# A change to a kernel

A Trainium2 kernel in raw Bass. Each change is traced through the code before it is run; then its result is given, and at the end why.

## The inputs

From the reference program:

~~~python
kernel_name = 'mk_xattn_ffn_d2_seqx_r4_53aaa3'
~~~

The reference program's inputs, by name, type and shape:

~~~text
x: float32 [4, 512, 256]
ctx_1024: float32 [4, 64, 256]
mask_1x1xSxS2_ik1: int32 [1, 1, 512, 64]
L0_xattn_tab_g: float32 [256]
L0_xattn_tab_b: float32 [256]
L0_xattn_vid_g: float32 [256]
L0_xattn_vid_b: float32 [256]
L0_xattn_Wq: float32 [256, 768]
L0_xattn_Wk: float32 [256, 768]
L0_xattn_Wv: float32 [256, 768]
L0_xattn_q_g: float32 [768]
L0_xattn_q_b: float32 [768]
L0_xattn_k_g: float32 [768]
L0_xattn_k_b: float32 [768]
L0_xattn_Wo: float32 [768, 256]
L0_xattn_bo: float32 [256]
L0_ffn_w1_w: float32 [1024, 256]
L0_ffn_w1_s: float32 [1024]
L0_ffn_w2_w: float32 [1024, 256]
L0_ffn_w2_s: float32 [1024]
L0_ffn_h1_w: float32 [1024, 1024]
L0_ffn_h1_s: float32 [1024]
L0_ffn_h2_w: float32 [1024, 1024]
L0_ffn_h2_s: float32 [1024]
L0_ffn_w3_w: float32 [256, 1024]
L0_ffn_w3_s: float32 [256]
L1_xattn_Wq: float32 [256, 256]
L1_xattn_bq: float32 [256]
L1_xattn_Wk: float32 [256, 256]
L1_xattn_bk: float32 [256]
L1_xattn_Wv: float32 [256, 256]
L1_xattn_bv: float32 [256]
L1_xattn_Wo: float32 [256, 256]
L1_xattn_bo: float32 [256]
L1_ffn_gate_w: float32 [256, 8]
L1_ffn_gate_b: float32 [8]
L1_ffn_w1: float32 [8, 256, 1024]
L1_ffn_b1: float32 [8, 1024]
L1_ffn_w2: float32 [8, 1024, 256]
L1_ffn_b2: float32 [8, 256]
~~~

## The kernel

This version passes the check below. Parts that the changes do not touch are left out, as marked.

~~~python
from contextlib import ExitStack
import numpy as np
import concourse.bass as bass
from concourse import mybir
F32 = mybir.dt.float32
F32R = mybir.dt.float32r
BF16 = mybir.dt.bfloat16
I32 = mybir.dt.int32
U32 = mybir.dt.uint32
ALU = mybir.AluOpType
ACT = mybir.ActivationFunctionType
AX = mybir.AxisListType
P = 128
B, S, D = 4, 512, 256
KEYS = 64
ROWS = B * KEYS
TT = S // P
# ... lines 18 to 26 left out
NG1 = H1 // G1
PAIRS1 = H1 // 2
HALF1 = G1 // 2
HID = 1024
KH = HID // P
E = 8
# ... lines 33 to 56 left out
def after(eng, sem, turn, per_turn, n):
    eng.wait_ge(sem, turn * per_turn + (n + 1))
class Order:
    def __init__(self, eng, sem, turn=None, per_turn=0):
        self.eng, self.sem, self.turn, self.per_turn, self.n = eng, sem, turn, per_turn, 0
    def mark(self, ins):
        ins.then_inc(self.sem, 1)
        self.n += 1
    def join(self):
        if self.turn is None:
            self.eng.wait_ge(self.sem, self.n)
        else:
            after(self.eng, self.sem, self.turn, self.per_turn, self.n)
# ... lines 70 to 74 left out
def build(nc, x, ctxt, mask, cols_d, rows_d, const_d, wk0_d, wv0_d, wq0_d, wo0_d, wk1_d, wv1_d, wq1_d, wo1_d,
          fw1_d, fw2_d, fh1_d, fh2_d, fw3_d, gate_w_d, ew1_d, ew2_d, eb2_d, rows_d2, ffn_copy, out):
    top = ExitStack()
    with top:
# ... lines 79 to 81 left out
        def sem(name):
            return top.enter_context(nc.semaphore(name))
        x_res = at("x_res", [P, NT, D], 0)
# ... lines 85 to 98 left out
        k1T = at("k1T", [P, NG1, ROWS], 27)
# ... lines 100 to 102 left out
        gate_w = at("gate_w", [P, KD, E], 37.0625)
# ... lines 104 to 149 left out
        k1_blocks = at("k1_blocks", [P, 2, NG1, HALF1, KEYS], 185.5)
# ... lines 151 to 155 left out
        xn_e = at("xn_e", [P, NT, D], 134.5)
        hT = at("hT", [P, 2, KH, P], 173.5)
        g_xT = at("g_xT", [P, TT, KD, P], 173.5)
# ... lines 159 to 197 left out
        ps = top.enter_context(nc.psum_tensor("ps", [P, 8, 512], F32))
        def con(name, n):
            return const[:, CONST_AT[name]:CONST_AT[name] + n]
# ... lines 201 to 207 left out
        ld_small, ld_kv, ld_x, ld_attn, ld_ffn, ld_h2 = (sem(n) for n in (
            "ld_small", "ld_kv", "ld_x", "ld_attn", "ld_ffn", "ld_h2"))
        ffn_copied = sem("ffn_copied")
        loop_sems = []
        def loop_sem(name):
            loop_sems.append(sem(name))
# ... lines 214 to 221 left out
        shift_own, shift_ready = sem("shift_own"), sem("shift_ready")
        f_tp_full, f_x_hi, f_x_lo, f_mm_full, f_act_out, f_up_taken, f_split, f_y_taken, f_var, f_norm, f_dve = (
            loop_sem("f_" + n) for n in ("tp_full", "x_hi", "x_lo", "mm_full", "act_out", "up_taken", "split",
                                         "y_taken", "var", "norm", "dve"))
        f_bits_sum, f_bits_or, f_checked = (sem("f_" + n) for n in ("bits_sum", "bits_or", "checked"))
        f_check_own = [sem(f"f_check_own{c}") for c in range(2)]
        e_tp_full, e_xT, e_up_full, e_h, e_down_full, e_sum, e_y_out = (
            sem("e_" + n) for n in ("tp_full", "xT", "up_full", "h", "down_full", "sum", "y_out"))
        ld_ew, rows_stored = sem("ld_ew"), sem("rows_stored")
        e_stored, e_gathered, e_w1, e_b2 = (
            [sem(f"e_{n}{u}") for u in range(TURN)] for n in ("stored", "gathered", "w1", "b2"))
# ... lines 233 to 243 left out
        def center_scale(dst, src, i):
            return nc.vector.tensor_scalar(dst, src, mean_var[:, i, 0:1], rstd[:, i:i + 1], ALU.subtract, ALU.mult)
# ... lines 246 to 268 left out
        def take_bits(dve, c, bank):
            dve.wait_ge(f_bits_sum, c + 1)
            nc.vector.tensor_copy(inexact[:, c:c + 1], ps[:, bank, 0:1]).then_inc(f_checked, 1)
        def normalise(pool, dst, batch, done, done_turn, per_turn, first, src=x_res):
# ... lines 273 to 279 left out
            pool.tensor_tensor(dst, dst, wide(rstd_all[:, bass.ts(batch, TT)]), ALU.mult).then_inc(done, 1)
        p_var, p_rstd, p_cnorm, p_knorm, p_pe, p_act, p_v1, p_dve = (sem("p_" + n) for n in (
            "var", "rstd", "cnorm", "knorm", "pe", "act", "v1", "dve"))
        p_keep, p_fill = (sem("p_" + n) for n in ("keep", "fill"))
        with nc.Block() as block:
            @block.sync
            def _(sp):
                sp.dma_start(c_raw[:], ctxt.rearrange("(r b) k d -> (b k) r d", r=2)).then_inc(ld_small, 16)
                sp.dma_start(const[:], const_d).then_inc(ld_small, 16)
                sp.dma_start(cols[:], cols_d).then_inc(ld_small, 16)
                sp.dma_start(rows[:], rows_d.partition_broadcast(P)).then_inc(ld_small, 16)
                for dst, src in ((wv0, wv0_d), (wk0, wk0_d), (wk1, wk1_d), (wv1, wv1_d)):
                    sp.dma_start(dst[:], src).then_inc(ld_kv, 16)
                sp.dma_start(mask_i[:], mask.rearrange("a b (j p) k -> p (a b j) k", p=P)).then_inc(ld_kv, 16)
                sp.dma_start(x_res[:], x_tiles).then_inc(ld_x, 16)
                for dst, src in ((wq0, wq0_d), (wo0, wo0_d), (wq1, wq1_d), (wo1, wo1_d), (gate_w, gate_w_d)):
                    sp.dma_start(dst[:], src).then_inc(ld_attn, 16)
                for dst, src in zip(ffn_copy, (fw1_d, fw2_d, fh1_d, fw3_d, fh2_d)):
                    sp.dma_start(dst, src).then_inc(ffn_copied, 16)
# ... lines 299 to 318 left out
            def _(dve):
# ... lines 320 to 328 left out
                for i in range(2):
                    center_scale(ctx_norm[:, i, :], c_raw[:, i, :], NT + i).then_inc(p_cnorm, 1)
# ... lines 331 to 333 left out
                for r in range(2):
                    half = slice(r * KEYS, (r + 1) * KEYS)
                    nc.vector.tensor_copy(each_key[half], ident[half, half].unsqueeze(1).broadcast_to(
                        [KEYS, G1, KEYS])).then_inc(p_keep, 1)
                def x_moments(src, first, n):
# ... lines 339 to 344 left out
                    add_eps(first, n).then_inc(p_var, 1)
# ... lines 346 to 423 left out
            def _(act):
                for n, (bank, one, two) in enumerate(((0, kvT, kvT2), (2, cT, cT2))):
                    for k in range(KD):
# ... lines 427 to 429 left out
                        nc.scalar.activation(one[:, k, :], src, ACT.Identity, **how).then_inc(p_act, 1)
# ... lines 431 to 447 left out
        def residual_tile(dve, order, turn, j, full, taken, var, kept, norm, bank, tmp, new, scale=None,
# ... lines 449 to 451 left out
            if scale is None and bias is None:
# ... lines 453 to 456 left out
                nc.vector.tensor_tensor(new[:, j % 2, :], x_tile, ps[:, bank, 0:D], ALU.add).then_inc(taken, 1)
# ... lines 458 to 462 left out
            nc.vector.tensor_tensor(tmp[:, j % 2, :], ps[:, bank, 0:D], by, op).then_inc(taken, 1)
# ... lines 464 to 470 left out
        def keep_tile(pool, turn, j, var, kept, new):
            after(pool, var, turn, TT, j + 1)
            pool.tensor_copy(x_res[:, bass.ts(turn * TT + j, 1), :], new[:, j % 2:j % 2 + 1, :]).then_inc(kept, 1)
# ... lines 474 to 478 left out
        with nc.Block() as block:
            @block.sync
            def _(sp):
                sp.wait_ge(ffn_copied, 16 * 5)
                for dst, src in zip((fw1, fw2, fh1, fw3), ffn_copy):
                    sp.dma_start(dst[:], src).then_inc(ld_ffn, 16)
            @block.gpsimd
            def _(pool):
# ... lines 487 to 490 left out
                def keys(b):
                    after(pool, a_s_full, b, TT, 0)
                    for h in range(2):
                        half = slice(h * DH0, (h + 1) * DH0)
                        after(pool, a_keys, b, 2, h)
                        pool.tensor_copy(k0_blocks[half, :, half], k0T[half, :, bass.ts(b, KEYS)])\
                            .then_inc(a_keys, 1)
                    after(pool, a_keys, b, 2, 2)
# ... lines 499 to 511 left out
                def divide(b, j):
                    after(pool, a_inv, b, TT, j + 1)
                    heads = a_tok[:, j, :].rearrange("p (n k) -> p n k", k=KEYS)
# ... lines 515 to 545 left out
            def _(pe):
# ... lines 547 to 556 left out
                def project(b, j):
                    after(pe, *((a_s_taken, b, TT, j - 1) if j < 2 else (a_q_taken, b, TT, j - 1)))
                    for h in range(2):
                        for k in range(KD):
                            ins = nc.tensor.matmul(ps[:, 2 + 2 * (j % 2) + h, 0:HALF], a_xT[:, k, j * P:(j + 1) * P],
                                                   wq0[:, k, h * HALF:(h + 1) * HALF],
                                                   start=(k == 0), stop=(k == KD - 1))
                    ins.then_inc(a_q_full, 1)
# ... lines 565 to 575 left out
                def probabilities(b):
                    after(pe, a_prob, b, TT, TT)
                    for g in range(PAIRS):
                        if g >= 2:
                            after(pe, a_pT_out, b, PAIRS, g - 1)
                        pair_columns(a_tok, g, a_pT_full)
                def scores(b, j):
                    if j == 0:
                        after(pe, a_qT_even, b, PAIRS // 2, PAIRS // 2)
                        after(pe, a_qT_odd, b, PAIRS // 2, PAIRS // 2)
                        after(pe, a_keys, b, 2, 2)
                    if j >= 2:
                        after(pe, a_s_taken, b, TT, j - 1)
                    for g in range(PAIRS):
                        ins = nc.tensor.matmul(ps[:, 2 + 2 * (j % 2) + g // 3, (g % 3) * P:(g % 3 + 1) * P],
                                               a_feat[:, g, j * P:(j + 1) * P], k0_blocks[:, g, :],
                                               start=True, stop=True)
                    ins.then_inc(a_s_full, 1)
                def heads(b):
                    after(pe, a_wo_taken, b, TT, 0)
                    after(pe, a_values, b, 2, 2)
                    for g in range(PAIRS):
                        after(pe, a_pT_out, b, PAIRS, g + 1)
                        if g >= 2:
                            after(pe, a_pv_out, b, PAIRS, g - 1)
                        nc.tensor.matmul(ps[:, 6 + g % 2, :], v0_blocks[:, g, :], a_pT[:, g, :],
                                         start=True, stop=True).then_inc(a_pv_full, 1)
# ... lines 603 to 610 left out
                def turn(b, first=False, last=False):
                    scores(b, 0)
                    for j in range(TT):
                        if j + 1 < TT:
                            scores(b, j + 1)
                        if not first:
                            output(b - 1, j)
                    if not last:
                        columns(b + 1)
                        project(b + 1, 0)
                        project(b + 1, 1)
                    probabilities(b)
                    if not last:
                        project(b + 1, 2)
                        project(b + 1, 3)
                    heads(b)
# ... lines 627 to 630 left out
                for j in range(TT):
                    project(0, j)
                queries(0)
                turn(0, first=True)
# ... lines 635 to 641 left out
            def _(act):
                def project(b):
                    for k in range(KD):
                        after(act, a_x_full, b, KD, k + 1)
                        nc.scalar.activation(a_xT[:, k, :], ps[:, k, :], ACT.Identity, scale=col("vid_g", k),
                                             bias=col("vid_b", k)).then_inc(a_x_out, 1)
                def queries(b):
                    for g in range(0, PAIRS, 2):
                        after(act, a_qT_full, b, PAIRS, g + 1)
                        nc.scalar.activation(a_feat[:, g, :], ps[:, g % 2, :], ACT.Identity,
                                             scale=scaled[:, g:g + 1], bias=scaled[:, PAIRS + g:PAIRS + g + 1])\
                            .then_inc(a_qT_even, 1)
                def turn(b, last=False):
# ... lines 655 to 657 left out
                    if not last:
                        project(b + 1)
                    for g in range(PAIRS):
                        after(act, a_pT_full, b, PAIRS, g + 1)
                        nc.scalar.activation(a_pT[:, g, :], ps[:, g % 2, :], ACT.Identity).then_inc(a_pT_out, 1)
                    for g in range(PAIRS):
                        after(act, a_pv_full, b, PAIRS, g + 1)
                        nc.scalar.activation(a_pT[:, g, :], ps[:, 6 + g % 2, :], ACT.Identity)\
# ... lines 666 to 668 left out
                project(0)
# ... lines 670 to 674 left out
            def _(dve):
                def queries(b):
# ... lines 677 to 681 left out
                    for j in range(TT):
# ... lines 683 to 686 left out
                        center_scale(a_q[:, j, :].rearrange("p (h n) -> p h n", h=2),
                                     ps[:, 2 + 2 * (j % 2):4 + 2 * (j % 2), 0:HALF], TT + j)\
                            .then_inc(a_q_taken, 1)
                    for g in range(1, PAIRS, 2):
                        after(dve, a_qT_full, b, PAIRS, g + 1)
                        nc.vector.tensor_scalar(a_feat[:, g, :], ps[:, g % 2, :], scaled[:, g:g + 1],
                                                scaled[:, PAIRS + g:PAIRS + g + 1], ALU.mult, ALU.add)\
                            .then_inc(a_qT_odd, 1)
                    order.end()
                def turn(b, first=False, last=False):
                    order = Order(dve, a_s_dve, b, 3 * TT)
                    def subtract_max(j):
                        after(dve, a_s_full, b, TT, j + 1)
                        top_ = head_max[:, j, 0:H0]
                        banks = ps[:, 2 + 2 * (j % 2):4 + 2 * (j % 2), 0:HALF].rearrange(
                            "p h (n k) -> p h n k", k=KEYS)
                        order.step(nc.vector.tensor_reduce(top_.rearrange("p (h n) -> p h n", h=2), banks, AX.X,
                                                           ALU.max))
                        for h in range(2):
                            ins = nc.vector.tensor_tensor(
                                a_tok[:, j, h * HALF:(h + 1) * HALF].rearrange("p (n k) -> p n k", k=KEYS),
                                banks[:, h], top_[:, h * HP:(h + 1) * HP].unsqueeze(2).broadcast_to([P, HP, KEYS]),
# ... lines 709 to 712 left out
                    def invert_sum(j):
                        after(dve, a_exp, b, TT, j + 1)
                        sums = head_sum[:, j, 0:H0]
                        order.step(nc.vector.tensor_reduce(
                            sums, a_tok[:, j, :].rearrange("p (n k) -> p n k", k=KEYS), AX.X, ALU.add))
                        nc.vector.reciprocal(sums, sums).then_inc(a_inv, 1)
                    rest = None if first else Order(dve, a_r_dve, b - 1, 3 * TT)
                    subtract_max(0)
                    for j in range(TT):
# ... lines 722 to 724 left out
                        if j and not first:
                            residual(rest, b - 1, j - 1)
                    if not first:
                        residual(rest, b - 1, TT - 1)
# ... lines 729 to 732 left out
                def residual(order, b, j):
                    residual_tile(dve, order, b, j, (a_wo_full, TT, 0), a_wo_taken, a_var, a_kept, a_norm,
                                  7 - j % 2, a_tmp, a_new, bias=row("bo0"))
                queries(0)
                turn(0, first=True)
# ... lines 738 to 745 left out
                for j in range(TT):
                    residual(order, B - 1, j)
# ... lines 748 to 762 left out
                after(pe, f_act_out, turn, F_HID, KH + n - 2 * KH + 1)
        F_MM = 4 * KH + TT
        LAST = B - 1
        LATE = 2
        g_act, g_own, hot_ready, expert_ready, token_ready, bf_ready, iota_full, count_full, place_hot, place_full, \
            weight_hot, weight_full, weight_ready, g_sub = (sem(n) for n in (
                "g_act", "g_own", "hot_ready", "expert_ready", "token_ready", "bf_ready", "iota_full", "count_full",
# ... lines 770 to 780 stand in the diff
        def ffn_sync(sp):
            sp.dma_start(fh2[:], ffn_copy[4]).then_inc(ld_h2, 16)
        def ffn_gpsimd(pool):
# ... lines 784 to 789 stand in the diff
                after(pool, f_norm, i, 2, 2)
                pool.tensor_tensor(shift_in[:, tiles], mean_all[:, tiles], rstd_all[:, tiles], ALU.mult)\
                    .then_inc(shift_own, 1)
                pool.wait_ge(shift_own, i + 1)
                pool.tensor_scalar(shift_in[:, tiles], shift_in[:, tiles], -1.0, None, ALU.mult)\
                    .then_inc(shift_ready, 1)
        def ffn_tensor(pe):
# ... lines 797 to 843 left out
            first, second = pe.value_load(inexact[0:1, 0:1]), None
            for i in range(B):
                after(pe, f_x_lo, i, KD, KD)
                for o in range(KH):
                    for n, w in ((2 * o, fw1), (2 * o + 1, fw2)):
                        ring_free(pe, i, n)
                        product(first, ps[:, ring_bank(n), :], w, f_xT, slice(o * P, (o + 1) * P),
                                slice(0, S), f_mm_full)
                for at_, w, src in ((2 * KH, fh1, f_ha), (3 * KH, fh2, f_hb)):
# ... lines 853 to 856 left out
                    flag = first if w is fh1 else second
                    parts = [slice(o * P, (o + 1) * P) for o in range(KH)]
                    ring_free(pe, i, at_)
                    ring_free(pe, i, at_ + 1)
                    two_products(flag, [ps[:, ring_bank(at_ + o), :] for o in range(2)], w, src, parts[0:2],
                                 [slice(0, S)] * 2, f_mm_full,
                                 lambda k: after(pe, f_split, i, F_HID, at_ - 2 * KH + k + 1))
                    for o in range(2, KH):
                        ring_free(pe, i, at_ + o)
                        product(flag, ps[:, ring_bank(at_ + o), :], w, src, parts[o], slice(0, S), f_mm_full)
                        if w is fh2 and i == LAST and o == 3:
                            after(pe, f_in, B, 2, 2)
                            attn1_columns(pe, 0)
                        if w is fh2 and i == LAST and o == 5:
# ... lines 871 to 876 left out
                two_products(first, [ps[:, ring_bank(4 * KH + j), 0:D] for j in range(2)], fw3, f_ha,
                             [slice(0, D)] * 2, tokens[0:2], f_mm_full,
                             lambda k: after(pe, f_split, i, F_HID, 2 * KH + k + 1), swap=True)
                for j in range(2, TT):
                    ring_free(pe, i, 4 * KH + j)
                    product(first, ps[:, ring_bank(4 * KH + j), 0:D], fw3, f_ha, slice(0, D), tokens[j],
                            f_mm_full, swap=True)
        def ffn_scalar(act):
            for i in range(B):
                for m in range(F_HID):
                    o = m % KH
                    n = 2 * o if m < KH else m + KH
                    after(act, f_mm_full, i, F_MM, n + 1)
# ... lines 890 to 893 left out
                    if i == LAST and m == 2 * KH + 3:
                        attn1_columns_out(act, 0)
                    if i == LAST and m == 2 * KH + 5:
                        attn1_queries_out(act, 0)
        def ffn_vector(dve):
# ... lines 899 to 906 left out
            for i in range(B):
                order = Order(dve, f_dve, i, F_HID + 3 * TT)
                for m in range(F_HID):
                    o = m % KH
                    raw = f_raw[:, m % 3, :]
                    if m < KH:
                        after(dve, f_mm_full, i, F_MM, 2 * o + 2)
                        after(dve, f_act_out, i, F_HID, m + 1)
                        nc.vector.scalar_tensor_tensor(raw, ps[:, ring_bank(2 * o + 1), :], col("w2_s", o), raw,
                                                       ALU.mult, ALU.mult).then_inc(f_up_taken, 1)
# ... lines 917 to 930 left out
                for j in range(TT):
                    after(dve, f_mm_full, i, F_MM, 4 * KH + j + 1)
                    x_tile = x_res[:, i * TT + j, :]
                    nc.vector.tensor_tensor(f_tmp[:, j % 2, :], ps[:, ring_bank(4 * KH + j), 0:D], row("s3"), ALU.mult)\
# ... lines 935 to 942 left out
        def attn1_columns(pe, b):
            if b:
                pe.wait_ge(c_z, TT * b)
            if b >= 3:
                pe.wait_ge(c_pv_out, NG1 * (b - 2))
# ... lines 948 to 951 left out
        def attn1_queries(pe, b):
            pe.wait_ge(c_x_out, KD * (b + 1))
            for o in range(NG1):
# ... lines 955 to 958 left out
        def attn1_columns_out(act, b):
            for k in range(KD):
                act.wait_ge(c_x_full, KD * b + k + 1)
                nc.scalar.activation(first_or(c_xT, b)[:, k, :], ps[:, k, :], ACT.Identity).then_inc(c_x_out, 1)
        def attn1_queries_out(act, b):
            for o in range(NG1):
                act.wait_ge(c_q_full, NG1 * b + o + 1)
                nc.scalar.activation(first_or(c_qT, b)[:, o, :], ps[:, o, :], ACT.Identity, scale=DH1 ** -0.5,
                                     bias=scaled[:, 2 * PAIRS + o:2 * PAIRS + o + 1]).then_inc(c_q_out, 1)
        def attn1_sync(sp):
            sp.wait_ge(c_s_full, TT)
            sp.dma_start(ew2[:], ew2_d.rearrange("e p k n -> p e k n")).then_inc(ld_ew, 16)
            rows_at = rows_d2.rearrange("(t p) d -> p t d", p=P)
            for b in range(B):
# ... lines 973 to 991 stand in the diff
                if b >= 2:
                    pool.wait_ge(c_pv_full, NG1 * (b - 1))
                for o in range(NG1):
                    pool.tensor_tensor(v1_blocks[:, b % 2, o * TT:(o + 1) * TT, :],
                                       v1[:, b, o * P:(o + 1) * P].rearrange("p (q c) -> p q c", c=2 * DH1),
                                       con("vmask", 2 * DH1).unsqueeze(1).broadcast_to([P, TT, 2 * DH1]), ALU.mult)\
                        .then_inc(c_values, 1)
            def add_bias(b):
                if b:
                    pool.wait_ge(c_z, TT * b)
                tiles = x_res[:, b * TT:(b + 1) * TT, :]
                pool.tensor_tensor(tiles, tiles, row("bo1").unsqueeze(1).broadcast_to([P, TT, D]), ALU.add)\
                    .then_inc(c_bo, 1)
            def divide(b, j):
                pool.wait_ge(c_inv, TT * b + j + 1)
                p = c_tok[b % 2][:, j]
                pool.tensor_tensor(p, p, head_sum[:, j, :].unsqueeze(2).broadcast_to([P, H1, KEYS]), ALU.mult)\
                    .then_inc(c_prob, 1)
            def rows_scale(b):
                tiles = slice(b * TT, (b + 1) * TT)
                pool.wait_ge(c_var, TT * (b + 1))
                rstd_pow(b * TT, TT).then_inc(c_norm, 1)
                pool.wait_ge(c_norm, b + 1)
                pool.tensor_tensor(shift_out[:, tiles], mean_var[:, tiles, 0], rstd[:, tiles], ALU.mult)\
# ... lines 1016 to 1025 stand in the diff
                    divide(b, j)
                if b >= 2:
                    rows_scale(b - 2)
            rows_scale(B - 2)
            for j in range(TT):
                pool.wait_ge(c_var, TT * LAST + j + 1)
                rstd_pow(TT * LAST + j).then_inc(c_norm, 1)
        def attn1_tensor(pe):
            def scores(b, j):
                n = b * TT + j
                if j == 0:
                    pe.wait_ge(c_q_out, NG1 * (b + 1))
                    pe.wait_ge(c_keys, NG1 * (b + 1))
                if n == 0:
                    after(pe, f_act_out, LAST, F_HID, F_HID)
                if n == 1:
                    after(pe, f_y_taken, LAST, TT, TT - 1 + 2)
                if n >= 2:
                    pe.wait_ge(c_sub, n - 1)
                halves = [(ps[:, 2 + 2 * (j % 2) + r, :], slice(r * KEYS, (r + 1) * KEYS)) for r in range(2)]
                for o in range(NG1):
                    for bank, half in halves:
                        nc.tensor.matmul(bank[:, o * D:(o + 1) * D], first_or(c_qT, b)[half, o, j * P:(j + 1) * P],
                                         k1_blocks[half, b % 2, o].rearrange("p g k -> p (g k)"),
                                         start=(o == 0), stop=False)
                for bank, half in halves:
                    ins = nc.tensor.matmul(bank, fillT[half, j * P:(j + 1) * P],
                                           each_key[half].rearrange("p g k -> p (g k)"), start=False, stop=True)
                ins.then_inc(c_s_full, 1)
            def probabilities(b, first, n):
                if first == 0:
# ... lines 1057 to 1064 stand in the diff
                    for j in range(TT):
                        ins = nc.tensor.transpose(ps[:, m % 2, j * P:(j + 1) * P],
                                                  c_tok[b % 2][:, j, 2 * m:2 * m + 2, :].rearrange("p a k -> p (a k)"),
                                                  ident)
                    ins.then_inc(c_pT_full, 1)
            def heads(b):
                pe.wait_ge(c_values, NG1 * (b + 1))
                pe.wait_ge(c_pT_even, PAIR_EVEN * (b + 1))
                pe.wait_ge(c_pT_odd, PAIR_EVEN * (b + 1))
                for o in range(NG1):
                    for q in range(TT):
                        ins = nc.tensor.matmul(ps[q * 2 * DH1:(q + 1) * 2 * DH1, o, :],
                                               v1_blocks[:, b % 2, o * TT + q, :],
                                               c_pT[:, q // 2 * TT + 2 * o + q % 2, :], start=True, stop=True)
                    ins.then_inc(c_pv_full, 1)
            def project(b, j):
                n = b * TT + j
                if j == 0:
                    pe.wait_ge(c_pv_out, NG1 * (b + 1))
                if n >= 2:
                    pe.wait_ge(c_wo_taken, n - 1)
                for o in range(NG1):
# ... lines 1087 to 1112 stand in the diff
                    ins = nc.tensor.transpose(ps[:, 2 + j % 2, k * P:(k + 1) * P],
                                              xn_e[:, TT * LAST + j, k * P:(k + 1) * P], ident)
                ins.then_inc(g_tp, 1)
            def last_gate_logits(j):
                pe.wait_ge(g_out, 2 * LAST + j + 1)
                for k in range(KD):
# ... lines 1119 to 1128 stand in the diff
                    project(b - 2, 0)
# ... lines 1130 to 1145 stand in the diff
                    project(b - 2, 2)
                if b >= 1:
                    probabilities(b - 1, 4, 2)
                if b >= 2:
                    project(b - 2, 3)
# ... lines 1151 to 1162 stand in the diff
                    last_gate_logits(j - 1)
            last_gate_logits(TT - 1)
        def attn1_scalar(act):
            def exponential(b, j):
                act.wait_ge(c_sub, TT * b + j + 1)
                nc.scalar.activation(c_tok[b % 2][:, j], c_tok[b % 2][:, j], ACT.Exp).then_inc(c_exp, 1)
            def rows_in(b):
                act.wait_ge(shift_ready, b + 1)
                act.wait_ge(c_x_full, KD * b)
                for j in range(TT):
# ... lines 1173 to 1187 stand in the diff
                    nc.scalar.activation(c_pT[:, m, :], ps[:, m % 2, :], ACT.Identity)\
                        .then_inc(c_pT_odd if m % 2 else c_pT_even, 1)
            def heads(b):
# ... lines 1191 to 1230 stand in the diff
                nc.scalar.activation(g_xT[:, j].rearrange("p k n -> p (k n)"), ps[:, 2 + j % 2, 0:D],
                                     ACT.Identity).then_inc(g_out, 1)
        def attn1_vector(dve):
            s_order = Order(dve, c_s_own)
            r_order = Order(dve, c_r_own)
            def subtract_max(b, j):
                dve.wait_ge(c_s_full, TT * b + j + 1)
                if b >= 2:
                    dve.wait_ge(c_pT_full, PAIRS1 * (b - 1))
                logits = ps[:, 2 + 2 * (j % 2):4 + 2 * (j % 2), :].rearrange("p o (g k) -> p (o g) k", k=KEYS)
                top_ = head_max[:, j, :]
                s_order.step(nc.vector.tensor_reduce(top_, logits, AX.X, ALU.max))
                nc.vector.tensor_tensor(c_tok[b % 2][:, j], logits, top_.unsqueeze(2).broadcast_to([P, H1, KEYS]),
                                        ALU.subtract).then_inc(c_sub, 1)
# ... lines 1245 to 1251 left out
            def residual(b, j):
                n = b * TT + j
                dve.wait_ge(c_wo_full, n + 1)
                if j == 0:
                    dve.wait_ge(c_bo, b + 1)
                x_tile = x_res[:, n, :]
                nc.vector.tensor_tensor(x_tile, x_tile, ps[:, 7 - j % 2, 0:D], ALU.add).then_inc(c_wo_taken, 1)
                dve.wait_ge(c_wo_taken, n + 1)
                moments(r_order, n, [x_tile])
                add_eps(n).then_inc(c_var, 1)
# ... lines 1262 to 1269 stand in the diff
                    row("gate_b", E).unsqueeze(1).broadcast_to([P, TT, E]), ALU.add).then_inc(g_logits, 1)
            def last_probabilities(m):
                dve.wait_ge(c_pT_full, PAIRS1 * LAST + m + 1)
                dve.wait_ge(c_pv_full, NG1 * LAST)
                nc.vector.tensor_copy(c_pT[:, m, :], ps[:, m % 2, :]).then_inc(c_pT_odd, 1)
            for b in range(B):
                subtract_max(b, 0)
                subtract_max(b, 1)
                if b >= 2:
                    residual(b - 2, 0)
                invert_sum(b, 0)
# ... lines 1281 to 1315 stand in the diff
                u = t % TURN
                e = sp.value_load(expert[0:1, t:t + 1], min_val=0, max_val=E - 1)
                if t >= TURN:
                    sp.wait_ge(e_h, 2 * (t - TURN + 1))
                sp.dma_start(ew1[u][:], ew1_d[bass.ts(e, 1)].rearrange("a p n -> p (a n)")).then_inc(e_w1[u], 16)
                if t >= TURN:
                    sp.wait_ge(e_sum, t - TURN + 1)
                else:
                    sp.wait_ge(rows_stored, 16 * 2 * B)
                sp.dma_start(eb2[:, u, :], eb2_d[bass.ts(e, 1), :].broadcast_to([P, D])).then_inc(e_b2[u], 16)
# ... lines 1326 to 1350 left out
        def moe_tensor(pe):
# ... lines 1352 to 1359 left out
            def up(t):
# ... lines 1361 to 1363 left out
                for h in range(2):
                    if t >= 2:
                        pe.wait_ge(e_h, 2 * (t - 2) + h + 1)
                    for q in range(4):
                        for k in range(KD):
                            at_ = k * HID + (4 * h + q) * P
                            ins = nc.tensor.matmul(ps[:, 2 + 2 * (t % 2) + h, q * P:(q + 1) * P],
                                                   ew1[u][:, at_:at_ + P], xsT[:, t % 2, k, :],
# ... lines 1372 to 1384 left out
            nc.tensor.matmul(ps[:, 5, 0:P], con("ones", P), con("before", P), start=True, stop=True)\
# ... lines 1386 to 1431 left out
        def moe_vector(dve):
            order = Order(dve, g_own)
            def spread(ap, n=E):
                return ap.unsqueeze(2).broadcast_to([P, NT, n])
            nc.vector.tensor_copy(g_before[:], con("before", P))
            nc.vector.tensor_copy(g_ones[:], con("ones", P)).then_inc(bf_ready, 1)
            for run in g_run:
                order.mark(nc.vector.memset(run[:, 0:NT, :], 0.0))
            for first in g_first:
                order.mark(nc.vector.memset(first[:, 0:E], 0.0))
            dve.wait_ge(iota_full, 1)
            order.mark(nc.vector.tensor_copy(g_iota[:], ps[:, 5, 0:P]))
            dve.wait_ge(g_logits, B)
            order.step(nc.vector.tensor_reduce(g_max[:], g_e[:], AX.X, ALU.max))
            order.step(nc.vector.tensor_tensor(g_eq[:], g_e[:], spread(g_max[:]), ALU.is_equal))
            order.step(nc.vector.tensor_tensor(
                g_eq[:], g_eq[:], con("down", E).unsqueeze(1).broadcast_to([P, NT, E]), ALU.mult))
# ... lines 1449 to 1460 left out
            order.step(nc.vector.tensor_tensor(
                g_cmp[:], run[:, 2 * NT - 1, :].unsqueeze(2).broadcast_to([P, E, NT]),
                con("full", NT).unsqueeze(1).broadcast_to([P, E, NT]), ALU.is_gt))
# ... lines 1464 to 1470 left out
            first = g_first[now]
            order.step(nc.vector.tensor_scalar(g_base[:], first[:, E - 1:2 * E - 1], float(P), None, ALU.mult))
            order.step(nc.vector.tensor_tensor(g_slot[:], run[:, NT - 1:2 * NT - 1, :],
                                               g_base[:].unsqueeze(1).broadcast_to([P, NT, E]), ALU.add))
# ... lines 1475 to 1478 left out
            order.step(nc.vector.tensor_tensor(g_slot[:], g_slot[:], g_hot[:], ALU.mult))
# ... lines 1480 to 1503 left out
            nc.vector.scalar_tensor_tensor(token_in[:], g_places[:, 2, :], float(P), g_places[:, 1, :],
                                           ALU.mult, ALU.add).then_inc(token_ready, 1)
# ... lines 1506 to 1533 left out
            for t in range(MT):
# ... lines 1535 to 1545 left out
                nc.vector.scalar_tensor_tensor(ys[:, u, :], ys[:, u, :], weight[:, t:t + 1], xs[:, u, D:2 * D],
                                               ALU.mult, ALU.add).then_inc(e_y_out, 1)
# ... lines 1548 to 1629 left out
~~~

## The check

Each version is built for the chip and then run in the instruction-level simulator with its race detector on. The run must end, and the outputs must be finite and agree with the reference within bounds. A version can fail by a data race, a semaphore race, a deadlock, NaN or inf, wrong values, a read of memory that it has not written, or a refusal by the build. The simulator fills memory that was never written with NaN and refuses most reads of bytes that still belong to an earlier tile.

## Change 1, to the kernel above

~~~diff
--- before.py
+++ after.py
@@ -770,11 +770,11 @@
                 "place_hot", "place_full", "weight_hot", "weight_full", "weight_ready", "g_sub"))
         c_z, c_x_full, c_x_out, c_q_full, c_q_out, c_s_full, c_sub, c_exp, c_inv, c_prob, c_pT_full, c_pT_even, c_pT_odd, \
             c_pv_full, c_pv_out, c_wo_full, c_wo_taken, c_keys, c_values, c_bo, c_var, c_norm, c_shift, c_xn, c_s_own, \
-            c_r_own, g_tp, g_out, g_mm, g_logits = (sem(n) for n in (
+            c_r_own, g_tp, g_out, g_mm, g_logits, c_xn_last = (sem(n) for n in (
                 "c_z", "c_x_full", "c_x_out", "c_q_full", "c_q_out", "c_s_full", "c_sub", "c_exp", "c_inv", "c_prob",
                 "c_pT_full", "c_pT_even", "c_pT_odd", "c_pv_full", "c_pv_out", "c_wo_full", "c_wo_taken", "c_keys",
                 "c_values", "c_bo", "c_var", "c_norm", "c_shift", "c_xn", "c_s_own", "c_r_own", "g_tp", "g_out", "g_mm",
-                "g_logits"))
+                "g_logits", "c_xn_last"))
         PAIR_EVEN = PAIRS1 // 2
         def first_or(buffers, b):
             return buffers[0] if b == 0 else buffers[1 + b % (len(buffers) - 1)]
@@ -784,6 +784,9 @@
             for i in range(B):
                 after(pool, f_tp_full, i, KD, KD)
                 normalise(pool, x_in[:], (i + 1) % B, f_in, i + 1, 2, 0)
+                if i == LAST:
+                    attn1_keys(pool, 0)
+                    attn1_keys(pool, 1)
                 after(pool, f_var, i, TT, TT)
                 keep_moments(pool, i, f_norm)
                 tiles = slice(i * TT, (i + 1) * TT)
@@ -973,19 +976,22 @@
                 tiles = slice(b * TT, (b + 1) * TT)
                 sp.wait_ge(c_wo_taken, TT * (b + 1))
                 sp.dma_start(rows_at[:, tiles, D:2 * D], x_res[:, tiles, :]).then_inc(rows_stored, 16)
-                sp.wait_ge(c_xn, TT * (b + 1))
+                if b < LAST:
+                    sp.wait_ge(c_xn, TT * (b + 1))
+                else:
+                    sp.wait_ge(c_xn_last, TT)
                 sp.dma_start(rows_at[:, tiles, 0:D], xn_e[:, tiles, :]).then_inc(rows_stored, 16)
+        def attn1_keys(pool, b):
+            if b == 0:
+                after(pool, f_mm_full, LAST, F_MM, 4 * KH)
+            if b >= 2:
+                pool.wait_ge(c_s_full, TT * (b - 1))
+            for o in range(NG1):
+                pool.tensor_tensor(k1_blocks[:, b % 2, o],
+                                   k1T[:, o, b * KEYS:(b + 1) * KEYS].unsqueeze(1).broadcast_to([P, HALF1, KEYS]),
+                                   con("kmask", HALF1).unsqueeze(2).broadcast_to([P, HALF1, KEYS]), ALU.mult)\
+                    .then_inc(c_keys, 1)
         def attn1_gpsimd(pool):
-            def keys(b):
-                if b == 0:
-                    after(pool, f_mm_full, LAST, F_MM, 4 * KH)
-                if b >= 2:
-                    pool.wait_ge(c_s_full, TT * (b - 1))
-                for o in range(NG1):
-                    pool.tensor_tensor(k1_blocks[:, b % 2, o],
-                                       k1T[:, o, b * KEYS:(b + 1) * KEYS].unsqueeze(1).broadcast_to([P, HALF1, KEYS]),
-                                       con("kmask", HALF1).unsqueeze(2).broadcast_to([P, HALF1, KEYS]), ALU.mult)\
-                        .then_inc(c_keys, 1)
             def values(b):
                 if b == 0:
                     after(pool, f_mm_full, LAST, F_MM, F_MM)
@@ -1016,10 +1022,9 @@
                     .then_inc(c_shift, 1)
                 pool.wait_ge(c_shift, 2 * b + 1)
                 pool.tensor_scalar(shift_out[:, tiles], shift_out[:, tiles], -1.0, None, ALU.mult).then_inc(c_shift, 1)
-            keys(0)
             for b in range(B):
-                if b < LAST:
-                    keys(b + 1)
+                if 1 <= b < LAST:
+                    attn1_keys(pool, b + 1)
                 add_bias(b)
                 values(b)
                 for j in range(TT):
@@ -1057,8 +1062,6 @@
                     pe.wait_ge(c_prob, TT * (b + 1))
                     if b + 2 < B:
                         pe.wait_ge(c_q_out, NG1 * (b + 3))
-                    else:
-                        pe.wait_ge(g_logits, b - 1)
                 for m in range(first, first + n):
                     if m >= 2:
                         pe.wait_ge(c_pT_odd if m % 2 else c_pT_even, b * PAIR_EVEN + m // 2)
@@ -1087,26 +1090,30 @@
                     ins = nc.tensor.matmul(ps[:, 7 - j % 2, 0:D], c_oT[:, o, j * P:(j + 1) * P], wo1[:, o, :],
                                            start=(o == 0), stop=(o == NG1 - 1))
                 ins.then_inc(c_wo_full, 1)
-            def gate_columns(b, bank):
+            def gate_columns(b):
                 pe.wait_ge(c_xn, TT * (b + 1))
-                if b < B - 2:
-                    pe.wait_ge(c_pv_out, NG1 * (b + 2))
+                if b == 0:
+                    pe.wait_ge(c_sub, TT * B)
+                else:
+                    pe.wait_ge(g_out, 2 * b)
                 for h in range(2):
                     for j in range(2):
                         for k in range(KD):
                             at_ = j * D + k * P
-                            ins = nc.tensor.transpose(ps[:, bank + h, at_:at_ + P],
+                            ins = nc.tensor.transpose(ps[:, 2 + h, at_:at_ + P],
                                                       xn_e[:, b * TT + 2 * h + j, k * P:(k + 1) * P], ident)
                     ins.then_inc(g_tp, 1)
-            def gate_logits(b, bank):
+            def gate_logits(b):
                 pe.wait_ge(g_out, 2 * (b + 1))
+                if b >= 2:
+                    pe.wait_ge(g_logits, b - 1)
                 for j in range(TT):
                     for k in range(KD):
-                        ins = nc.tensor.matmul(ps[:, bank, j * E:(j + 1) * E], g_xT[:, j, k, :], gate_w[:, k, :],
+                        ins = nc.tensor.matmul(ps[:, 4 + b % 2, j * E:(j + 1) * E], g_xT[:, j, k, :], gate_w[:, k, :],
                                                start=(k == 0), stop=(k == KD - 1))
                 ins.then_inc(g_mm, 1)
             def last_gate_columns(j):
-                pe.wait_ge(c_xn, TT * LAST + j + 1)
+                pe.wait_ge(c_xn_last, j + 1)
                 if j >= 2:
                     pe.wait_ge(g_out, 2 * LAST + j - 1)
                 for k in range(KD):
@@ -1119,10 +1126,9 @@
                     ins = nc.tensor.matmul(ps[:, 0, j * E:(j + 1) * E], g_xT[:, j, k, :], gate_w[:, k, :],
                                            start=(k == 0), stop=(k == KD - 1))
                 ins.then_inc(g_mm, 1)
-            for b in range(B + 1):
-                if b < B:
-                    scores(b, 0)
-                    scores(b, 1)
+            for b in range(B):
+                scores(b, 0)
+                scores(b, 1)
                 if b < LAST:
                     attn1_columns(pe, b + 1)
                 if b >= 2:
@@ -1130,16 +1136,10 @@
                     project(b - 2, 1)
                 if b < LAST:
                     attn1_queries(pe, b + 1)
-                if b >= 3:
-                    gate_columns(b - 3, 0)
-                if b < B:
-                    scores(b, 2)
-                if b >= 3:
-                    gate_logits(b - 3, 0)
+                scores(b, 2)
                 if b >= 1:
                     probabilities(b - 1, 0, 2)
-                if b < B:
-                    scores(b, 3)
+                scores(b, 3)
                 if b >= 1:
                     probabilities(b - 1, 2, 2)
                 if b >= 2:
@@ -1151,12 +1151,25 @@
                 if b >= 1:
                     probabilities(b - 1, 6, 2)
                     heads(b - 1)
-            gate_columns(B - 2, 4)
+            project(B - 2, 0)
+            project(B - 2, 1)
+            gate_columns(0)
+            probabilities(LAST, 0, 2)
+            gate_logits(0)
+            probabilities(LAST, 2, 2)
+            project(B - 2, 2)
+            probabilities(LAST, 4, 2)
+            project(B - 2, 3)
+            probabilities(LAST, 6, 2)
+            heads(LAST)
+            gate_columns(1)
             project(LAST, 0)
             project(LAST, 1)
-            gate_logits(B - 2, 1)
+            gate_logits(1)
+            gate_columns(2)
             project(LAST, 2)
             project(LAST, 3)
+            gate_logits(2)
             for j in range(TT):
                 last_gate_columns(j)
                 if j:
@@ -1173,15 +1186,13 @@
                     t = b * TT + j
                     nc.scalar.activation(x_in[:, j, :], x_res[:, t, :], ACT.Identity, scale=rstd_all[:, t:t + 1],
                                          bias=shift_in[:, t:t + 1]).then_inc(c_z, 1)
-            def rows_out(b):
+            def rows_out(b, first=0, n=TT):
                 act.wait_ge(c_shift, 2 * (b + 1))
-                for t in range(b * TT, (b + 1) * TT):
+                for t in range(b * TT + first, b * TT + first + n):
                     nc.scalar.activation(xn_e[:, t, :], x_res[:, t, :], ACT.Identity, scale=rstd[:, t:t + 1],
                                          bias=shift_out[:, t:t + 1]).then_inc(c_xn, 1)
             def probabilities(b, first, n):
                 for m in range(first, first + n):
-                    if b == LAST and m % 2:
-                        continue
                     act.wait_ge(c_pT_full, PAIRS1 * b + m + 1)
                     if m == 0 and b:
                         act.wait_ge(c_pv_full, NG1 * b)
@@ -1191,40 +1202,45 @@
                 for o in range(NG1):
                     act.wait_ge(c_pv_full, NG1 * b + o + 1)
                     nc.scalar.activation(c_oT[:, o, :], ps[:, o, :], ACT.Identity).then_inc(c_pv_out, 1)
-            def gate_columns(b, bank):
+            def gate_columns(b):
                 for h in range(2):
                     act.wait_ge(g_tp, 2 * b + h + 1)
                     if b:
                         act.wait_ge(g_mm, b)
                     nc.scalar.activation(g_xT[:, 2 * h:2 * h + 2].rearrange("p j k n -> p (j k n)"),
-                                         ps[:, bank + h, :], ACT.Identity).then_inc(g_out, 1)
+                                         ps[:, 2 + h, :], ACT.Identity).then_inc(g_out, 1)
             rows_in(1)
-            for b in range(B + 1):
+            for b in range(B):
                 if b < LAST:
                     attn1_columns_out(act, b + 1)
-                if b < B:
-                    exponential(b, 0)
-                    exponential(b, 1)
+                exponential(b, 0)
+                exponential(b, 1)
                 if b < LAST:
                     attn1_queries_out(act, b + 1)
-                if b >= 3:
-                    rows_out(b - 3)
-                    gate_columns(b - 3, 0)
                 if b + 2 < B:
                     rows_in(b + 2)
+                if b == LAST:
+                    rows_out(0)
                 if b >= 1:
                     probabilities(b - 1, 0, 2)
-                if b < B:
-                    exponential(b, 2)
+                exponential(b, 2)
                 if b >= 1:
                     probabilities(b - 1, 2, 4)
-                if b < B:
-                    exponential(b, 3)
+                exponential(b, 3)
                 if b >= 1:
                     probabilities(b - 1, 6, 2)
                     heads(b - 1)
-            rows_out(B - 2)
-            gate_columns(B - 2, 4)
+            gate_columns(0)
+            probabilities(LAST, 0, 1)
+            rows_out(1, 0, 2)
+            probabilities(LAST, 2, 1)
+            rows_out(1, 2, 2)
+            probabilities(LAST, 4, 1)
+            probabilities(LAST, 6, 1)
+            gate_columns(1)
+            heads(LAST)
+            rows_out(2)
+            gate_columns(2)
             for j in range(TT):
                 act.wait_ge(g_tp, 2 * LAST + j + 1)
                 act.wait_ge(g_mm, LAST)
@@ -1262,8 +1278,9 @@
             def last_rows_out(j):
                 t = TT * LAST + j
                 dve.wait_ge(c_norm, B - 1 + j + 1)
-                center_scale(xn_e[:, t, :], x_res[:, t, :], t).then_inc(c_xn, 1)
-            def gate_logits(b, bank):
+                center_scale(xn_e[:, t, :], x_res[:, t, :], t).then_inc(c_xn_last, 1)
+            def gate_logits(b):
+                bank = 4 + b % 2 if b < LAST else 0
                 dve.wait_ge(g_mm, b + 1 if b < LAST else LAST + TT)
                 nc.vector.tensor_tensor(
                     g_e[:, b * TT:(b + 1) * TT, :], ps[:, bank, 0:TT * E].rearrange("p (t e) -> p t e", e=E),
@@ -1281,35 +1298,36 @@
                 subtract_max(b, 2)
                 if b >= 2:
                     residual(b - 2, 1)
-                if b >= 3:
-                    gate_logits(b - 3, 0)
                 invert_sum(b, 1)
                 subtract_max(b, 3)
                 invert_sum(b, 2)
-                if b >= 2:
+                if 2 <= b < LAST:
                     residual(b - 2, 2)
                 invert_sum(b, 3)
+                if b == LAST:
+                    residual(b - 2, 2)
                 if b >= 2:
                     residual(b - 2, 3)
             residual(B - 2, 0)
             residual(B - 2, 1)
-            gate_logits(B - 3, 0)
             last_probabilities(1)
+            gate_logits(0)
             last_probabilities(3)
             residual(B - 2, 2)
             last_probabilities(5)
             residual(B - 2, 3)
             last_probabilities(7)
             residual(LAST, 0)
+            gate_logits(1)
             residual(LAST, 1)
             last_rows_out(0)
-            gate_logits(B - 2, 1)
             residual(LAST, 2)
             last_rows_out(1)
             residual(LAST, 3)
             last_rows_out(2)
+            gate_logits(2)
             last_rows_out(3)
-            gate_logits(LAST, 0)
+            gate_logits(LAST)
         def moe_sync(sp):
             sp.wait_ge(expert_ready, 1)
             for t in range(MT):
~~~

### Trace

1. Hunks in order.
   - A new semaphore `c_xn_last` is added to both the name tuple and the string tuple.
   - `ffn_gpsimd` at `i == LAST` gains `attn1_keys(pool, 0)` and `attn1_keys(pool, 1)`, before the `f_var` wait. They write `k1_blocks` and count `c_keys`.
   - `attn1_sync` waits on `c_xn_last` for b = 3.
   - `keys` becomes the outer function `attn1_keys`. The attention Pool loop calls it only for b = 1, 2.
   - PE `probabilities` loses its `g_logits` wait.
   - PE `gate_columns` is fixed to banks 2, 3, and `gate_logits` to bank 4 + b%2. The waits on `c_sub` and `g_out` in `gate_columns` and the one on `g_logits` in `gate_logits` are new.
   - The PE loop ends at B with an unrolled tail.
   - ACT gets a partial `rows_out`, no odd skip, fixed banks and a new tail.
   - DVE: `last_rows_out` counts `c_xn_last`, `gate_logits` picks its bank, `residual(1, 2)` moves after `invert_sum(3, 3)`, and the tail is reordered.

2. Names. Both tuples gain one entry at the end, so they match. `attn1_keys` is a local of `build`. `ffn_gpsimd` needs it when called, and the functions there are all defined before the code that would call them; the call itself is in left-out lines. Closed as far as printed.

3. Can the early keys deadlock? Pool waits `f_mm_full` for turn 3 at 4*KH = 32. PE reaches product 32 after `after(pe, f_in, B, 2, 2)`, value 10. The `normalise` calls are batch 0 plus four in the loop, 5*2 = 10, and the last sits before the keys on the Pool queue. `attn1_columns(pe, 0)` and the query step need ACT only as printed. `f_var` and `f_norm` of turn 3 concern the y tiles, products 33 to 36. No cycle.

4. Do the early keys overwrite live bytes? `k1_blocks` is 2*2*4*64*4 = 4096 B at 185.5 KiB, up to 189.5. Formerly Pool had also passed `f_var` of turn 3. Now only product 32 guards the write. That wait covers what PE reads up to the `fh2` products, such as `f_hb`. The `at` lines for the f buffers are left out, so whether a buffer used by the y tiles or the third f_ha pass lies there cannot be told. The wait kept in `keys` would fit an overlap with `f_hb`. `hT` ends at 181.5 and `g_xT` at 177.5, both clear of it.

5. `c_keys` counts: keys 0 and 1 give 4; keys(2) waits `c_s_full` 4, keys(3) waits 8. PE `scores(b, 0)` waits 2*(b+1). Slot b%2 is rewritten only after `scores(b-2, 3)`. `add_bias(0)` now follows directly, but Pool has still passed product 32 and `f_var` earlier on its queue. Holds.

6. Is the removed `g_logits` wait in `probabilities` needed? It protected banks 0, 1 from gate work, which no longer uses them until the end. For b = 2 the last contents are `heads(1)`. `project(1, 0)` in trip 3 waits `c_pv_out` 4, before `probabilities(2, 0, 2)`. For b = 3, `project(2, 0)` waits `c_pv_out` 6, again before. Bank reuse from m = 2 waits `c_pT_even` 13 and for m = 3 `c_pT_odd` 13. Closed by the two `project` waits.

7. Banks 2 to 5 after scores. `gate_columns(0)` waits `c_xn` 4 and `c_sub` TT*B = 16, the last DVE reads of all four banks. `gate_columns(1)` waits `g_out` 2 and (2) waits 4, the ACT reads of banks 2, 3. `gate_logits(0)` writes bank 4, (1) bank 5, (2) bank 4 again after `g_logits` 1, the DVE read of batch 0. No two engines meet in a bank.

8. `last_gate_columns(0)` and (1) have no `g_out` wait, yet banks 2, 3 held batch 2. Is that a race? `gate_logits(2)`, before them on PE, waits `g_out` 6. For j = 2 the wait is 7. `last_gate_logits` writes bank 0, last used by `heads(LAST)` and read by ACT; `project(LAST, 0)` waited `c_pv_out` 8. Closed.

9. The iota matmul of `moe_tensor` writes bank 5, which DVE `gate_logits(1)` now reads. PE's `last_gate_columns(0)` waits `c_xn_last` 1. DVE raises it after `gate_logits(1)`, with `residual(LAST, 1)` and its own-semaphore waits between. The Trainium skill's PSUM page calls the VectorE queue strict FIFO, and those waits also separate completions. Closed. Bank 4 of batch 2 is read before `last_rows_out(3)`, awaited by `last_gate_columns(3)`.

10. `g_xT`. ACT batch 1 waits `g_mm` 1, batch 2 waits 2, the last tiles wait 3. `g_mm` totals 3 + 4 = 7 = `LAST + TT`, the DVE wait. `g_tp` is 6 + j + 1 for the last tiles. `g_logits` ends at 4 = B.

11. `c_xn`: ACT counts 4, then 6, 8, then 12. PE waits 4, 8, 12; sync waits the same, then `c_xn_last` 4. With one engine per semaphore, DVE cannot meet an ACT wait. `rows_out(1, 0, 2)` and (1, 2, 2) cover t = 4 to 7. A use of `c_xn` in left-out moe lines cannot be checked.

12. Trip 3 deadlock test. DVE `invert_sum(3, 3)` needs `exponential(3, 3)`, which ACT runs after `probabilities(2, 2, 4)`. PE m = 4, 5 follow `project(1, 2)`, n = 6, waiting `c_wo_taken` 5 = `residual(1, 0)`, already done. `project(1, 3)` waits 6 = `residual(1, 1)`, done. The delayed `residual(1, 2)` gives 7, needed first by `project(2, 0)`. `rows_out(0)` waits `c_shift` 2, from Pool's `rows_scale(0)` at the end of trip 2. No cycle.

13. Tail by engine.
   - PE `gate_columns(0)` leads to ACT `gate_columns(0)`, after `heads(2)`; then `gate_logits(0)` and DVE after `last_probabilities(1)`, whose wait of 26 PE has issued.
   - PE m = 4 needs `c_pT_even` 14, ACT m = 2 after `rows_out(1, 0, 2)`. That needs `c_shift` 4, Pool after `c_var` 8 from `residual(1, 3)`. Done.
   - `project(2, 2)` needs 9 = `residual(2, 0)`; `project(2, 3)` needs 10.
   - ACT `gate_columns(1)` precedes `heads(LAST)`. PE issues `gate_columns(1)` before `project(LAST, 0)`, with `c_xn` 8 from ACT already ahead. No cycle.
   - DVE `gate_logits(1)` needs PE past `project(LAST, 1)`, `c_wo_taken` 12 = `residual(2, 3)`. Done.
   - `gate_columns(2)` needs `c_xn` 12, from `c_shift` 6 and `c_var` 12. `project(LAST, 2)` needs 13 = `residual(LAST, 0)`.
   - `gate_logits(2)` on DVE needs that of PE, which needs `g_logits` 1 and `g_out` 6, both free. `last_rows_out(3)` then releases PE.

14. `c_pT` and `c_oT`. ACT m = 0 of b = 3 waits `c_pv_full` 6, DVE likewise. ACT copies m = 0, 2, 4, 6 and DVE 1, 3, 5, 7, so the dropped odd skip is matched by the n = 1 calls. `c_pT_odd` passes from ACT to DVE after `heads(2)` had waited 12. `heads(LAST)` on ACT writes `c_oT` after `c_pv_full` 7, and PE matmuls complete in order, past `project(2, 3)`.

15. Weighing. Every printed count and bank closes. The riskiest new access is the early write of `k1_blocks`, held by `after(pool, f_mm_full, LAST, F_MM, 4 * KH)`, whose adequacy rests on an unprinted layout. Next comes bank 5 against the iota matmul, closed by `pe.wait_ge(c_xn_last, j + 1)`. The forecast is a pass; a data race from the layout would be the first failure otherwise.

Verdict before the run: it passes the check (chance of passing: 83 in 100).

### Result

The version passed the check. It also gave the right result on a Trainium2 chip.

## Why change 1 passed

A near version failed with a semaphore race:

~~~text
SemaphoreRace: DVE (I-11460) increments semaphore 227:c_xn from 12 to 13 and is not ordered after SP (I-2191)'s wait for it >= 12, which can be met by Activation (I-10123) (incremented it to 9), Activation (I-10124) (incremented it to 10), Activation (I-10125) (incremented it to 11), Activation (I-10126) (incremented it to 12) and also by Activation (I-10123) (incremented it to 9), Activation (I-10124) (incremented it to 10), Activation (I-10125) (incremented it to 11) and this update: on hardware the wait may pass after either.
~~~

From that version to this one:

~~~diff
--- before.py
+++ after.py
@@ -771,9 +771,9 @@
         c_z, c_x_full, c_x_out, c_q_full, c_q_out, c_s_full, c_sub, c_exp, c_inv, c_prob, c_pT_full, c_pT_even, c_pT_odd, \
             c_pv_full, c_pv_out, c_wo_full, c_wo_taken, c_keys, c_values, c_bo, c_var, c_norm, c_shift, c_xn, c_s_own, \
-            c_r_own, g_tp, g_out, g_mm, g_logits = (sem(n) for n in (
+            c_r_own, g_tp, g_out, g_mm, g_logits, c_xn_last = (sem(n) for n in (
                 "c_z", "c_x_full", "c_x_out", "c_q_full", "c_q_out", "c_s_full", "c_sub", "c_exp", "c_inv", "c_prob",
                 "c_pT_full", "c_pT_even", "c_pT_odd", "c_pv_full", "c_pv_out", "c_wo_full", "c_wo_taken", "c_keys",
                 "c_values", "c_bo", "c_var", "c_norm", "c_shift", "c_xn", "c_s_own", "c_r_own", "g_tp", "g_out", "g_mm",
-                "g_logits"))
+                "g_logits", "c_xn_last"))
         PAIR_EVEN = PAIRS1 // 2
         def first_or(buffers, b):
@@ -977,5 +977,8 @@
                 sp.wait_ge(c_wo_taken, TT * (b + 1))
                 sp.dma_start(rows_at[:, tiles, D:2 * D], x_res[:, tiles, :]).then_inc(rows_stored, 16)
-                sp.wait_ge(c_xn, TT * (b + 1))
+                if b < LAST:
+                    sp.wait_ge(c_xn, TT * (b + 1))
+                else:
+                    sp.wait_ge(c_xn_last, TT)
                 sp.dma_start(rows_at[:, tiles, 0:D], xn_e[:, tiles, :]).then_inc(rows_stored, 16)
         def attn1_keys(pool, b):
@@ -1111,5 +1114,5 @@
                 ins.then_inc(g_mm, 1)
             def last_gate_columns(j):
-                pe.wait_ge(c_xn, TT * LAST + j + 1)
+                pe.wait_ge(c_xn_last, j + 1)
                 if j >= 2:
                     pe.wait_ge(g_out, 2 * LAST + j - 1)
@@ -1276,5 +1279,5 @@
                 t = TT * LAST + j
                 dve.wait_ge(c_norm, B - 1 + j + 1)
-                center_scale(xn_e[:, t, :], x_res[:, t, :], t).then_inc(c_xn, 1)
+                center_scale(xn_e[:, t, :], x_res[:, t, :], t).then_inc(c_xn_last, 1)
             def gate_logits(b):
                 bank = 4 + b % 2 if b < LAST else 0
~~~

The weakest place is the moved `gate_columns(2)`. In the earlier kernel ACT and DVE both counted `c_xn`. PE issued `gate_columns(B - 2, 4)`, which waits for `c_xn` 12, before `project(LAST, 0)`. DVE's `residual(LAST, 0)` waits for that projection, so `last_rows_out(0)` could not count until ACT had reached 12.

Change 1 puts `gate_columns(2)` after `project(LAST, 1)`. `residual(LAST, 1)` and then `last_rows_out(0)` can now finish while ACT's `rows_out(2)` is unfinished. With a shared semaphore, three ACT increments and the DVE one also make 12. The message says this of SP's wait: ACT's updates to 9, 10 and 11 "and this update". SP could then store `xn_e` before the last tile of batch 2 is written. PE's wait for 12 is likely exposed too, though the message does not name it.

`center_scale(...).then_inc(c_xn_last, 1)` removes DVE from `c_xn`. SP's `sp.wait_ge(c_xn_last, TT)` and PE's `pe.wait_ge(c_xn_last, j + 1)` follow it, so 12 now means twelve ACT tiles. The deciding rule fits the message: an increment that the wait does not count must be ordered after the wait or after the increments that it counts. This version gave the right result on the chip; the near version on a chip is not run.

The trace in hindsight. The forecast was right. Step 11 decided it: "With one engine per semaphore, DVE cannot meet an ACT wait." It did not say that moving `gate_columns(2)` had removed the old ordering, and step 15 ranked other places as riskier. Step 3 is false in "after `after(pe, f_in, B, 2, 2)`, value 10": the printed `after` gives 4 * 2 + 3 = 11. The starting value of `f_in` is left out. Step 3's count of ten increments rested on left-out lines, step 4 on an unprinted layout with a guess about `f_hb`, and step 9 on the unprinted call order of the iota matmul. The pass settles the check for the early key writes and the iota bank; the correct chip run is evidence for that run only.

To carry over. When reordering moves a consumer's wait past work that releases a second engine, check every semaphore both engines count: the moved wait may have been what kept the second engine's increments from meeting waits meant for the first.
